# A change to a kernel

A Trainium2 kernel in raw Bass. Each change is traced through the code before it is run; then its result is given, and at the end why.

## The inputs

From the reference program:

~~~python
kernel_name = 'mk_xattn_ffn_d2_seqx_r8_5e05f7'
~~~

The reference program's inputs, by name, type and shape:

~~~text
x: float32 [128, 64, 128]
ctx_1024: float32 [128, 64, 128]
mask_BxS2_bf0: bool [128, 64]
L0_xattn_Wq: float32 [128, 128]
L0_xattn_bq: float32 [128]
L0_xattn_Wk: float32 [128, 128]
L0_xattn_bk: float32 [128]
L0_xattn_Wv: float32 [128, 128]
L0_xattn_bv: float32 [128]
L0_xattn_Wo: float32 [128, 128]
L0_xattn_bo: float32 [128]
L0_ffn_norm_scale: float32 [128]
L0_ffn_gate_w: float32 [32, 128]
L0_ffn_gate_b: float32 [32]
L0_ffn_w1: float32 [32, 256, 128]
L0_ffn_b1: float32 [32, 256]
L0_ffn_w2: float32 [32, 128, 128]
L0_ffn_b2: float32 [32, 128]
L1_xattn_Wq: float32 [128, 128]
L1_xattn_bq: float32 [128]
L1_xattn_Wk: float32 [128, 128]
L1_xattn_bk: float32 [128]
L1_xattn_Wv: float32 [128, 128]
L1_xattn_bv: float32 [128]
L1_xattn_Wo: float32 [128, 128]
L1_xattn_bo: float32 [128]
L1_ffn_gate_w: float32 [8, 128]
L1_ffn_w1: float32 [8, 352, 128]
L1_ffn_w3: float32 [8, 352, 128]
L1_ffn_w2: float32 [8, 128, 352]
~~~

## The kernel

This version passes the check below. Parts that the changes do not touch are left out, as marked.

~~~python
from contextlib import ExitStack
from functools import partial
import concourse.bass as bass
from concourse import mybir
F32 = mybir.dt.float32
BF16 = mybir.dt.bfloat16
F16 = mybir.dt.float16
I32 = mybir.dt.int32
U32 = mybir.dt.uint32
U8 = mybir.dt.uint8
ALU = mybir.AluOpType
ACT = mybir.ActivationFunctionType
AX = mybir.AxisListType
P = 128
B, S, D = 128, 64, 128
HEADS = 16
HD = D // HEADS
TOKENS = B * S
TILES = TOKENS // P
ITERS = TILES // 2
UNITS = 4
# ... lines 22 to 24 left out
E0, K0, F0 = 32, 4, 128
# ... lines 26 to 28 left out
SLOT_TILES = [TOKENS * K0 // P + E0, TOKENS * K1 // P + 2 * E1]
# ... lines 30 to 36 left out
class Step:
    def __init__(self, m, c, base=0):
        self.m, self.c, self.base = m, c, base
        self.n = m * 2 + c
        self.half = m + c // 2
        self.par = c % 2
        self.g = self.n + base
    def at(self, k):
        return Step(self.m, self.c + k, self.base)
    def first(self, k):
        return isinstance(self.g, int) and self.g < k
class Quad(Step):
    def __init__(self, m4, c, base=0):
# ... lines 50 to 53 left out
    def at(self, k):
        return Quad(self.m4, self.c + k, self.base)
class Oct(Step):
    def __init__(self, m8, c, base=0):
# ... lines 58 to 62 left out
    def at(self, k):
        return Oct(self.m8, self.c + k, self.base)
def hold(eng, sem, value):
    eng.wait_ge(sem, value)
    eng.nop(nofuse=True)
def build(nc, a, out, ts, ys, bias_parts):
    with ExitStack() as ctx:
        def sb(name, shape, dt=F32):
            return ctx.enter_context(nc.sbuf_tensor(name, shape, dt))
        def sem(name):
            return ctx.enter_context(nc.semaphore(name))
        bank = [ctx.enter_context(nc.psum_tensor(f"bank{i}", [P, 512], F32)) for i in range(8)]
        X = sb("X", [P, TILES, D])
# ... lines 76 to 84 left out
        ident = sb("ident", [P, P])
        head_of = sb("head_of", [P, 4])
        before = sb("before", [P, P], BF16)
        ones_b = sb("ones_b", [P, P], BF16)
# ... lines 89 to 98 left out
        bo3 = [sb(f"bo3_{q}", [P, D], BF16) for q in range(2)]
# ... lines 100 to 107 left out
        def carve(width, dt=F32):
            lo = place[0]
            place[0] += width if dt in (F32, I32, U32) else (width + 1) // 2
            assert place[0] <= ARENA, place[0]
            v = arena[:, lo:place[0]]
            return v if dt == F32 else v.bitcast(dt)
# ... lines 114 to 116 left out
        def carve2(width, dt=F32):
            return [carve(width, dt) for _ in range(2)]
# ... lines 119 to 139 left out
        with nc.Block() as block:
# ... lines 141 to 178 left out
            def _(dve):
# ... lines 180 to 198 left out
                nc.vector.tensor_scalar(mask_rows[:].rearrange("b i s -> b (i s)"), mask_u8, MASKED, None,
                                        ALU.mult).then_inc(setup_dve, 1)
                dve.wait_ge(bv_wo, 1)
                nc.vector.tensor_tensor(bo_f.rearrange("p (l d) -> p l d", l=2),
                                        bank[0][:, 0:2 * D].rearrange("p (l d) -> p l d", l=2), bias_r[:],
                                        ALU.add).then_inc(bo_split, 1)
# ... lines 205 to 216 left out
                for c in (1, 2):
                    dve.wait_ge(bo_split, 5 + 2 * c)
                    for q in range(2):
                        nc.vector.scalar_tensor_tensor(bo3[q][:], bo_p[c][:, q * D:(q + 1) * D], ident[:, c:c + 1],
                                                       bo3[q][:], ALU.mult, ALU.add).then_inc(bo_split, 1)
# ... lines 222 to 234 left out
                pool.wait_ge(setup_pool, 2)
        x_rows = a["x"].rearrange("b s d -> (b s) d").rearrange("(i p) d -> p i d", p=P)
        ctx_rows = a["ctx_1024"].rearrange("b s d -> (b s) d").rearrange("(i p) d -> p i d", p=P)
        ts_rows = ts.rearrange("(i p) d -> p i d", p=P)
        ys_rows = ys.rearrange("(g c p) d -> g p c d", c=GROUP, p=P)
# ... lines 240 to 252 stand in the diff
            ctx_t = carve2(2 * D)
            xn = carve2(2 * D)
            CX = carve2(4 * D)
            QKs = carve2(4 * D)
            Qt, Kt = [v[:, 0:2 * D] for v in QKs], [v[:, 2 * D:4 * D] for v in QKs]
            QKe, QKr = (carve(4 * D), carve(4 * D)) if layer else (None, None)
            Kbd, Qbd = carve2(1024), carve2(1024)
            Mk = None if layer else carve2(2 * S, BF16)
            mxT = carve(2 * P)
            Pt = [carve(512) for _ in range(UNITS)]
            rec = carve(2 * D)
            aoT = carve2(2 * D)
# ... lines 265 to 273 stand in the diff
            gw = gate_w[:, E0:E0 + E1] if layer else gate_w[:, 0:E0]
            U_, O_, R_, M_, P_ = bank[0:4], bank[4], bank[5], bank[6], bank[7]
            base = layer * ITERS
            def tiles(buf, i):
                return buf[:, bass.ds(i.n * 2, 2), :]
            def bodies(eng, body):
                at = lambda n: body(Step(0, n, base), lambda k: 0 <= n + k < ITERS)
                for n in range(-4, 4):
                    at(n)
# ... lines 283 to 289 stand in the diff
                def _(sp):
                    def load(i):
                        q = i.par
                        if not i.first(2):
                            sp.wait_ge(s["cx_psum"], i.g - 1)
                        if not layer:
                            sp.dma_start(tiles(X, i), x_rows[:, bass.ds(i.n * 2, 2), :]).then_inc(x_in[q], 16)
                        sp.dma_start(ctx_t[q].rearrange("p (i d) -> p i d", i=2),
                                     ctx_rows[:, bass.ds(i.n * 2, 2), :]).then_inc(ctx_in[q], 16)
                    def store(i):
                        sp.wait_ge(s["t_ready"], i.g + 1)
# ... lines 301 to 307 left out
                    with sp.Fori(STORE_LAG // 2, ITERS // 2) as m:
                        for c in range(2):
                            load(Step(m, c, base))
                            store(Step(m, c - STORE_LAG, base))
                    for n in range(ITERS - STORE_LAG, ITERS):
                        store(Step(0, n, base))
                    for q in range(2):
                        sp.wait_ge(t_stored[q], 16 * (ITERS + base) // 2)
                    if layer:
# ... lines 317 to 334 stand in the diff
                            hold(pool, s["moments_a"], i.g + 1)
                            nc.gpsimd.tensor_scalar(ve, small["mv_a"][i.par].rearrange("p (i c) -> p i c", i=2)[:, :, 1],
                                                    EPS, None, ALU.add).then_inc(s["eps_a"], 1)
                        pool.wait_ge(s["eps_a"], i.g + 1)
                        nc.gpsimd.tensor_tensor(rs, ve, power[:, 0:2], ALU.pow).then_inc(s["rstd_a"], 1)
                    def spread(i, dst, src, done):
                        nc.gpsimd.tensor_tensor(
# ... lines 342 to 344 left out
                            ALU.mult).then_inc(s[done], 1)
                    def scale_outputs(i):
# ... lines 347 to 350 left out
                        w = 2 if layer else 4
                        if not layer:
                            hold(pool, s["moments_r"], i.g + 1)
                            nc.gpsimd.tensor_scalar(ve[:, 2:4], var, 1.0 + EPS, EPS * EPS, ALU.mult, ALU.add)
                            nc.gpsimd.tensor_scalar(ve[:, 0:2], var, EPS, None, ALU.add).then_inc(s["pool_r"], 1)
                            nc.gpsimd.tensor_scalar(nm, mean, -1.0, None, ALU.mult).then_inc(s["mean_r"], 1)
                        pool.wait_ge(s["pool_r"], i.g + 1)
                        nc.gpsimd.tensor_tensor(rs[:, 0:w], ve[:, 0:w], power[:, 0:w], ALU.pow).then_inc(s["mean_r"], 1)
                        pool.wait_ge(s["mean_r"], i.g * 2 + 2)
                        last = nc.gpsimd.tensor_tensor(
                            small["mm"][q][:, 0:w].rearrange("p (c i) -> p c i", i=2),
                            rs[:, 0:w].rearrange("p (c i) -> p c i", i=2),
                            nm.unsqueeze(1).broadcast_to([P, w // 2, 2]), ALU.mult)
                        if not layer:
                            last = nc.gpsimd.tensor_scalar(small["rs1"][q], rs[:, 0:2], 1.0, None, ALU.add)
                        last.then_inc(s["rstd_r"], 1)
                    def keep_top(i):
                        hold(pool, s["chosen"], i.g + 1)
                        nc.gpsimd.tensor_copy(tiles(top, i), tp[i.par].rearrange("p (i e) -> p i e", i=2))
                        nc.gpsimd.tensor_copy(tiles(top_at, i), ta[i.par].rearrange("p (i e) -> p i e", i=2)
                                              ).then_inc(s["top_kept"], 1)
                    def body(i, on):
                        ex, nx, pp, p3 = i.at(2), i.at(1), i.at(-2), i.at(-3)
# ... lines 374 to 377 left out
                        if on(1):
                            if not nx.first(2):
                                pool.wait_ge(s["t_psum"], (nx.g - 1) * UNITS)
                            pool.nop(nofuse=True)
                            nc.gpsimd.tensor_copy(Mk[nx.par].rearrange("p (i s) -> p i s", i=2),
                                                  tiles(mask_rows, nx)).then_inc(s["mask_here"], 1)
                            pool.wait_ge(s["keys"], nx.n + 1)
                            spread(nx, Kbd, Kt, "kbd")
                            pool.wait_ge(s["queries"], nx.n + 1)
# ... lines 387 to 410 stand in the diff
                def _(dve):
                    def stats(i, st, mv, stats_sem, moments_sem):
                        q = i.par
                        for j in range(2):
                            nc.vector.bn_stats(st[q][:, 6 * j:6 * j + 6],
                                               X[:, bass.ds(i.n * 2 + j, 1), :].rearrange("p i d -> p (i d)")
                                               ).then_inc(s[stats_sem], 1)
                        hold(dve, s[stats_sem], i.g * 2 + 2)
                        for j in range(2):
                            last = nc.vector.bn_aggr(mv[q][:, 2 * j:2 * j + 2], st[q][:, 6 * j:6 * j + 6])
                        last.then_inc(s[moments_sem], 1)
                        if layer:
                            hold(dve, s[moments_sem], i.g + 1)
                            moments = mv[q].rearrange("p (i c) -> p i c", i=2)
                            if mv is small["mv_r"]:
                                nc.vector.tensor_scalar(small["nm"][q], moments[:, :, 0], -1.0, None, ALU.mult
                                                        ).then_inc(s["mean_r"], 1)
# ... lines 428 to 433 stand in the diff
                            last = nc.vector.tensor_scalar(
                                dst[q][:, j * D:(j + 1) * D],
                                X[:, bass.ds(i.n * 2 + j, 1), :].rearrange("p i d -> p (i d)"),
                                mv[q][:, 2 * j:2 * j + 1], rs[q][:, j:j + 1], ALU.subtract, ALU.mult)
                        return last
                    def score_unit(i, r):
                        g4 = i.g * UNITS
                        dve.wait_ge(s["score_psum"], g4 + r + 1)
                        nc.vector.tensor_reduce(mx[:].rearrange("p (w c) -> p w c", w=2)[:, :, 32 * r:32 * r + 4],
                                                U_[r][:, :].rearrange("p (w j k) -> p w j k", w=2, j=4), AX.X, ALU.max
                                                ).then_inc(s["score_max"], 1)
                    def max_rows(i):
                        dve.wait_ge(s["mx_psum"], i.g + 1)
                        nc.vector.tensor_copy(mxT, R_[:, 0:2 * P]).then_inc(s["mx_here"], 1)
                    def read_logits(i):
                        dve.wait_ge(s["gate_psum"], i.g + 1)
                        src = R_[:, 0:2 * n_e].rearrange("p (i e) -> p i e", i=2)
                        q = i.par
                        dst = lg[q][:, 0:2 * n_e].rearrange("p (i e) -> p i e", i=2)
                        if layer:
                            nc.vector.tensor_copy(dst, src).then_inc(s["logits"], 1)
                        else:
                            nc.vector.tensor_tensor(dst, src, gate_b[:].unsqueeze(1).broadcast_to([P, 2, E0]),
                                                    ALU.add).then_inc(s["logits"], 1)
                    def choose(i):
                        q = i.par
                        if not i.first(2):
                            dve.wait_ge(s["top_kept"], i.g - 1)
                        hold(dve, s["logits"], i.g + 1)
                        for j in range(2):
                            nc.vector.max(tp[q][:, 8 * j:8 * j + 8], lg[q][:, j * n_e:(j + 1) * n_e]
                                          ).then_inc(s["top8"], 1)
                        hold(dve, s["top8"], i.g * 2 + 2)
                        for j in range(2):
                            last = nc.vector.max_index(ta[q][:, 8 * j:8 * j + 8], tp[q][:, 8 * j:8 * j + 8],
                                                       lg[q][:, j * n_e:(j + 1) * n_e])
                        last.then_inc(s["chosen"], 1)
                    def divide(i):
                        q = i.par
                        dve.wait_ge(s["o_psum"], i.g + 1)
                        nc.vector.reciprocal(rec, O_[:, 2 * D:4 * D]).then_inc(s["o_recip"], 1)
                        dve.wait_ge(s["o_recip"], i.g + 1)
                        nc.vector.tensor_tensor(aoT[q], O_[:, 0:2 * D], rec, ALU.mult).then_inc(s["o_normed"], 1)
                    def weigh(i, buf, src, b0, b1, tab, done):
                        for h, b in ((0, b0), (1, b1)):
                            at = slice(h * 2 * D, (h + 1) * 2 * D)
                            last = nc.vector.scalar_tensor_tensor(
                                buf[:, at].rearrange("p (b s) -> p b s", s=S),
                                src[:, at].rearrange("p (b s) -> p b s", s=S), b,
                                tab[:].unsqueeze(1).broadcast_to([P, 4, S]), ALU.add, ALU.mult)
                        last.then_inc(s[done], 1)
                    def rotate(i):
                        dve.wait_ge(s["rot_psum"], i.n + 1)
# ... lines 487 to 499 stand in the diff
                                score_unit(i, r)
# ... lines 501 to 528 stand in the diff
                        act.wait_ge(s["t_psum"], i.g * UNITS + r + 1)
                        nc.scalar.activation(Pt[r], U_[r][:, :], ACT.Exp, scale=SCALE).then_inc(s["probs"], 1)
                    def projections(i):
                        if layer:
                            act.wait_ge(s["rope"], i.n + 1)
                            for dst, src, done in ((Kbd, Kt, "kbd"), (Qbd, Qt, "qbd")):
                                for j in range(4):
                                    last = nc.scalar.activation(
                                        dst[i.par].rearrange("p (b j k) -> p b j k", b=4, j=4)[:, :, j, :],
                                        src[i.par].rearrange("p (b k) -> p b k", b=4), ACT.Copy,
                                        scale=head_of[:, j:j + 1])
                                last.then_inc(s[done], 1)
                        else:
                            act.wait_ge(s["qk_psum"], i.n + 1)
                            nc.scalar.activation(Kt[i.par], P_[:, 2 * D:4 * D], ACT.Identity, bias=bk
                                                 ).then_inc(s["keys"], 1)
                            nc.scalar.activation(Qt[i.par], P_[:, 0:2 * D], ACT.Identity, bias=bq
                                                 ).then_inc(s["queries"], 1)
                    def place_values(i):
                        act.wait_ge(s["v_psum"], i.g + 1)
# ... lines 549 to 555 left out
                        last.then_inc(s["vbd"], 1)
                    def expert_rows(i):
                        q = i.par
                        act.wait_ge(s["rstd_r"], i.g + 1)
                        if not i.first(2):
                            act.wait_ge(t_stored[q], 16 * (i.half + base // 2))
                            act.wait_ge(s["tt_psum"], i.g - 1)
                        act.nop(nofuse=True)
                        mm, rs = small["mm"][q], small["rs_r"][q]
                        c = 0 if layer else 2
                        for j in range(2):
                            last = nc.scalar.activation(
                                t[q][:, j * D:(j + 1) * D],
                                X[:, bass.ds(i.n * 2 + j, 1), :].rearrange("p i d -> p (i d)"), ACT.Identity,
                                bias=mm[:, c + j:c + j + 1], scale=rs[:, c + j:c + j + 1])
                        last.then_inc(s["t_ready"], 1)
                    def add_normalised(i):
                        q = i.par
                        act.wait_ge(s["t_ready"], i.g + 1)
                        act.nop(nofuse=True)
                        for j in range(2):
# ... lines 577 to 602 stand in the diff
                    tiles_rb = [(r, b) for b in range(2) for r in range(UNITS)]
                    def scores(i):
                        pe.wait_ge(s["kbd"], i.g + 1)
                        pe.wait_ge(s["rope"] if layer else s["queries"], i.n + 1)
                        if not i.first(1):
                            pe.wait_ge(s["probs"], i.g * UNITS)
                        if not layer:
                            pe.wait_ge(s["mask_here"], i.n + 1)
# ... lines 611 to 630 left out
                    def maxima(i):
                        pe.wait_ge(s["score_max"], (i.g + 1) * UNITS)
                        for w in range(2):
                            last = nc.tensor.transpose(R_[:, w * P:(w + 1) * P], mx[:, w * P:(w + 1) * P], ident[:])
                        last.then_inc(s["mx_psum"], 1)
                    def turned(i):
# ... lines 637 to 663 left out
                    def values(i):
                        pe.wait_ge(s["vbd"], i.g + 1)
                        pe.wait_ge(s["probs"], (i.g + 1) * UNITS)
                        if not i.first(1):
                            pe.wait_ge(s["o_normed"], i.g)
# ... lines 669 to 685 left out
                    def inputs(i):
                        q = i.par
                        pe.wait_ge(ctx_in[q], (i.half + i.base // 2 + 1) * 16)
                        pe.wait_ge(s["normed"], i.g + 1)
                        for w in range(2):
                            nc.tensor.transpose(M_[:, w * P:(w + 1) * P], ctx_t[q][:, w * P:(w + 1) * P], ident[:])
                        for w in range(2):
                            last = nc.tensor.transpose(M_[:, (2 + w) * P:(3 + w) * P],
                                                       xn[q][:, w * P:(w + 1) * P], ident[:])
                        last.then_inc(s["cx_psum"], 1)
                    def projections(i, out_, wq, wk, done):
# ... lines 697 to 704 stand in the diff
                            values(pv)
                        if on(1):
                            pe.wait_ge(s["cx"], nx.g + 1)
# ... lines 708 to 766 stand in the diff
        ranks = sem("ranks")
        expo = sem("expo")
        at_least = sem("at_least")
        owner = sem("owner")
        slot_iota = sem("slot_iota")
# ... lines 772 to 914 left out
        def invert(layer):
# ... lines 916 to 929 left out
            with nc.Block() as block:
# ... lines 931 to 981 left out
                def _(act):
# ... lines 983 to 986 left out
                    for n in range(PAIRS):
# ... lines 988 to 991 left out
                        for j in range(2):
                            at = (2 * n + j) % QUARTER
                            last = nc.scalar.activation(
                                by_id[c].rearrange("p (i k s) -> p i k s", i=2, k=K)[:, j, :, :],
                                hot_low[c].rearrange("p (i s k) -> p i k s", i=2, k=K)[:, j, :, :], ACT.Copy,
                                scale=ids[:, at:at + 1])
# ... lines 998 to 1066 left out
        def gather_and_store(block, XE, YE, groups, base, final=None):
# ... lines 1068 to 1092 left out
            def _(pool):
# ... lines 1094 to 1096 left out
                def gather(i, j):
# ... lines 1098 to 1170 left out
        def experts0():
# ... lines 1172 to 1180 left out
            with nc.Block() as block:
                gather_and_store(block, XE, YE, groups, 0)
                @block.tensor
                def _(pe):
                    held = [ctx.enter_context(pe.register(f"experts{q}")) for q in range(2)]
                    def hidden(i, half, own):
# ... lines 1187 to 1191 left out
                        for c in (2 * half, 2 * half + 1):
                            x_e = own[c]
                            h = H_[2 * i.par + half][:, 256 * (c % 2):256 * (c % 2) + 256]
                            nc.tensor.matmul(h, ones_b[:], b12[:, bass.ds(x_e, 1), 0:256], start=True, stop=False,
                                             skip_group_check=True)
# ... lines 1197 to 1199 left out
                    def body(i, ahead, main, behind):
                        nx, pv = i.at(1), i.at(-1)
# ... lines 1202 to 1219 left out
                        if behind:
# ... lines 1221 to 1224 left out
                            for c in range(GROUP):
# ... lines 1226 to 1229 left out
                                last = nc.tensor.matmul(y, AT[pv.par][:, c * P:(c + 1) * P],
                                                        W0b[:, bass.ds(x_e, 1), :], start=False, stop=True,
                                                        skip_group_check=True)
# ... lines 1233 to 1235 left out
                def _(act):
                    def body(i, ahead, main, behind):
                        nx, pv = i.at(1), i.at(-1)
# ... lines 1239 to 1249 left out
                def _(dve):
# ... lines 1251 to 1263 left out
                    def body(i, ahead, main, behind):
                        nx, pv = i.at(1), i.at(-1)
# ... lines 1266 to 1432 left out
        def finish():
            place[0] = 0
            gb, gi, res = final_buffers()
# ... lines 1436 to 1458 left out
def kernel(**inputs):
# ... lines 1460 to 1468 left out
    half = np.arange(D).reshape(HEADS, 2, HD // 2)[:, ::-1].reshape(-1)
# ... lines 1470 to 1501 left out
    ts = nc.dram_tensor("expert_rows", (TOKENS, ROW), F32, kind="Internal").ap()
    ys = nc.dram_tensor("slot_results", (SLOT_TILES[0] * P, D), F32, kind="Internal").ap()
# ... lines 1504 to 1507 left out
~~~

## The check

Each version is built for the chip and then run in the instruction-level simulator with its race detector on. The run must end, and the outputs must be finite and agree with the reference within bounds. A version can fail by a data race, a semaphore race, a deadlock, NaN or inf, wrong values, a read of memory that it has not written, or a refusal by the build. The simulator fills memory that was never written with NaN and refuses most reads of bytes that still belong to an earlier tile.

## Change 1, to the kernel above

~~~diff
--- before.py
+++ after.py
@@ -240,13 +240,13 @@
         x_in = [sem(f"x_in{q}") for q in range(2)]
         ctx_in = [sem(f"ctx_in{q}") for q in range(2)]
         t_stored = [sem(f"t_stored{q}") for q in range(2)]
-        summed_in = [[sem(f"summed_in{k}_{q}") for q in range(2)] for k in range(K0)]
+        gathered = [sem(f"gathered{q}") for q in range(2)]
         weights_out = sem("weights_out")
         names = ("stats_a", "moments_a", "eps_a", "rstd_a", "normed", "cx_psum", "cx", "v_psum", "vbd", "qk_psum",
                  "qk", "rot_psum", "rot", "keys", "queries", "rope", "kbd", "qbd", "score_psum", "score_max", "mx_psum",
                  "mx_here", "t_psum", "probs", "o_psum", "o_recip", "o_normed", "wo_psum",
                  "added", "stats_r", "moments_r", "pool_r", "rstd_r", "mean_r", "t_ready", "tt_psum", "tt",
-                 "gate_psum", "logits", "top8", "chosen", "top_kept", "neg_mean", "mask_here")
+                 "gate_psum", "logits", "top8", "chosen", "top_kept", "row_sum", "combined", "mask_here", "mean_a")
         s = {n: sem(n) for n in names}
         def attention(layer):
             place[0] = 0
@@ -265,9 +265,12 @@
             t = carve2(2 * D)
             tT = carve2(2 * D)
             lg, tp, ta = carve2(2 * (E1 if layer else E0)), carve2(16), carve2(16, U32)
-            small = {n: carve2(w) for n, w in (("st_a", 12), ("mv_a", 4), ("ve_a", 2), ("rs_a", 2), ("st_r", 12),
+            small = {n: carve2(w) for n, w in (("st_a", 12), ("mv_a", 4), ("ve_a", 2), ("rs_a", 2), ("mm_a", 2), ("st_r", 12),
                                                ("mv_r", 4), ("ve_r", 4), ("rs_r", 4), ("nm", 2), ("mm", 4),
                                                ("rs1", 2))}
+            gb = carve2(2 * K0 * D) if layer else None
+            rows_sum = carve(2 * D) if layer else None
+            late = 3 if layer else 2
             wq, wk, wv, wo = (Wm[:, 4 * layer + n, :] for n in range(4))
             bq, bk = bias_t[:, 2 * layer:2 * layer + 1], bias_t[:, 2 * layer + 1:2 * layer + 2]
             n_e = E1 if layer else E0
@@ -283,7 +286,7 @@
                 with eng.Fori(2, (ITERS - 4) // 2) as m:
                     for c in range(2):
                         body(Step(m, c, base), lambda k: True)
-                for n in range(ITERS - 4, ITERS + 3):
+                for n in range(ITERS - 4, ITERS + 4):
                     at(n)
             with nc.Block() as block:
                 @block.sync
@@ -317,18 +320,15 @@
                         sp.wait_ge(expert_in, 64)
                 @block.gpsimd
                 def _(pool):
-                    def sum_rows(i, k):
-                        if k > 0:
-                            hold(pool, summed_in[k - 1][i.par], (i.half + 1) * 32)
-                        if k == K0 - 1 and i.n >= 2:
-                            hold(pool, summed_in[k][i.par], i.half * 32)
+                    def gather(i, k):
+                        if k == 0 and i.n >= 2:
+                            hold(pool, s["combined"], i.n - 1)
                         for j in range(2):
-                            at = i.n * 2 + j
+                            at, to = i.n * 2 + j, (j * K0 + k) * D
                             nc.gpsimd.indirect_dma_start(
-                                out=X[:, at:at + 1, :].rearrange("p i d -> p (i d)"), out_offset=None, in_=ys,
+                                out=gb[i.par][:, to:to + D], out_offset=None, in_=ys,
                                 in_offset=bass.IndirectOffsetOnAxis(ap=slot[:, at, k:k + 1], axis=0),
-                                compute_op=ALU.add,
-                            ).then_inc(summed_in[k][i.par], 16)
+                            ).then_inc(gathered[i.par], 16)
                     def scale_inputs(i):
                         ve, rs = small["ve_a"][i.par], small["rs_a"][i.par]
                         if not layer:
@@ -387,24 +387,24 @@
                             spread(nx, Qbd, Qt, "qbd")
                         if on(-3):
                             keep_top(p3)
-                    def body_with_sums(i, on):
+                    def body_with_gathers(i, on):
                         if on(5):
-                            sum_rows(i.at(5), 0)
+                            gather(i.at(5), 0)
                         if on(-2):
                             scale_outputs(i.at(-2))
-                        if on(4):
-                            sum_rows(i.at(4), 2)
-                        if on(2):
-                            scale_inputs(i.at(2))
-                        if on(-3):
-                            keep_top(i.at(-3))
                         if on(5):
-                            sum_rows(i.at(5), 1)
-                        if on(4):
-                            sum_rows(i.at(4), 3)
+                            gather(i.at(5), 1)
+                        if on(3):
+                            scale_inputs(i.at(3))
+                        if on(5):
+                            gather(i.at(5), 2)
+                        if on(-4):
+                            keep_top(i.at(-4))
+                        if on(5):
+                            gather(i.at(5), 3)
                     if layer:
-                        for n in range(-5, ITERS + 3):
-                            body_with_sums(Step(0, n, base), lambda k: 0 <= n + k < ITERS)
+                        for n in range(-5, ITERS + 4):
+                            body_with_gathers(Step(0, n, base), lambda k: 0 <= n + k < ITERS)
                     else:
                         bodies(pool, body)
                 @block.vector
@@ -428,6 +428,23 @@
                             nc.vector.tensor_scalar((small["ve_r"] if mv is small["mv_r"] else small["ve_a"])[q][:, 0:2],
                                                     moments[:, :, 1], EPS, None, ALU.add
                                                     ).then_inc(s["pool_r" if mv is small["mv_r"] else "eps_a"], 1)
+                    def combine(i):
+                        q = i.par
+                        hold(dve, gathered[q], (i.half + 1) * 16 * 2 * K0)
+                        nc.vector.tensor_reduce(rows_sum.rearrange("p (i d) -> p i d", i=2),
+                                                gb[q].rearrange("p (i k d) -> p i d k", i=2, k=K0), AX.X, ALU.add
+                                                ).then_inc(s["row_sum"], 1)
+                        hold(dve, s["row_sum"], i.n + 1)
+                        nc.vector.tensor_tensor(tiles(X, i), tiles(X, i), rows_sum.rearrange("p (i d) -> p i d", i=2),
+                                                ALU.add).then_inc(s["combined"], 1)
+                    def offsets(i):
+                        q = i.par
+                        dve.wait_ge(s["rstd_a"], i.g + 1)
+                        for j in range(2):
+                            last = nc.vector.tensor_scalar(
+                                small["mm_a"][q][:, j:j + 1], small["mv_a"][q][:, 2 * j:2 * j + 1],
+                                small["rs_a"][q][:, j:j + 1], -1.0, ALU.mult, ALU.mult)
+                        last.then_inc(s["mean_a"], 1)
                     def normalise(i, dst, mv, rs):
                         q = i.par
                         for j in range(2):
@@ -487,13 +504,17 @@
                         weigh(i, QKr, M_, bias_t[:, 4:5], bias_t[:, 5:6], sin, "rot")
                         dve.wait_ge(s["rot"], i.n + 1)
                         nc.vector.tensor_tensor(QKs[i.par], QKe, QKr, ALU.add).then_inc(s["rope"], 1)
+                    def add_output(i):
+                        hold(dve, s["wo_psum"], i.g + 1)
+                        nc.vector.tensor_tensor(tiles(X, i), R_[:, 0:2 * D].rearrange("p (i d) -> p i d", i=2),
+                                                tiles(X, i), ALU.add).then_inc(s["added"], 1)
+                    def output_stats(i):
+                        hold(dve, s["added"], i.g + 1)
+                        stats(i, small["st_r"], small["mv_r"], "stats_r", "moments_r")
                     def body(i, on):
-                        ex, nx, pv, pp = i.at(2), i.at(1), i.at(-1), i.at(-2)
+                        ex, pv, pp = i.at(2), i.at(-1), i.at(-2)
                         if on(2):
-                            if layer:
-                                hold(dve, summed_in[K0 - 1][ex.par], (ex.half + 1) * 32)
-                            else:
-                                hold(dve, x_in[ex.par], (ex.half + 1) * 16)
+                            hold(dve, x_in[ex.par], (ex.half + 1) * 16)
                             stats(ex, small["st_a"], small["mv_a"], "stats_a", "moments_a")
                         if on(0):
                             for r in range(UNITS):
@@ -501,28 +522,47 @@
                             max_rows(i)
                         if on(-1):
                             divide(pv)
-                        if layer and on(1):
+                        if on(2):
+                            offsets(ex)
+                        if on(-1):
+                            add_output(pv)
+                        if on(-2):
+                            read_logits(pp)
+                        if on(-1):
+                            output_stats(pv)
+                        if on(-2):
+                            choose(pp)
+                    def body_with_sums(i, on):
+                        ex, nx, pv, p3 = i.at(2), i.at(1), i.at(-1), i.at(-3)
+                        if on(3):
+                            hold(dve, s["combined"], i.at(3).n + 1)
+                            stats(i.at(3), small["st_a"], small["mv_a"], "stats_a", "moments_a")
+                        if on(0):
+                            for r in range(UNITS):
+                                score_unit(i, r)
+                            max_rows(i)
+                        if on(-1):
+                            divide(pv)
+                        if on(1):
                             dve.wait_ge(s["qk_psum"], nx.g + 1)
                             if not (isinstance(nx.n, int) and nx.n < 1):
                                 dve.wait_ge(s["rope"], nx.n)
                             weigh(nx, QKe, P_, bq, bk, cos, "qk")
-                        if layer and on(1):
                             rotate(nx)
+                        if on(-3):
+                            read_logits(p3)
                         if on(2):
                             hold(dve, s["rstd_a"], ex.g + 1)
                             normalise(ex, xn, small["mv_a"], small["rs_a"]).then_inc(s["normed"], 1)
                         if on(-1):
-                            hold(dve, s["wo_psum"], pv.g + 1)
-                            nc.vector.tensor_tensor(tiles(X, pv), R_[:, 0:2 * D].rearrange("p (i d) -> p i d", i=2),
-                                                    tiles(X, pv), ALU.add).then_inc(s["added"], 1)
-                        if on(-2):
-                            read_logits(pp)
+                            add_output(pv)
+                        if on(-3):
+                            choose(p3)
                         if on(-1):
-                            hold(dve, s["added"], pv.g + 1)
-                            stats(pv, small["st_r"], small["mv_r"], "stats_r", "moments_r")
-                        if on(-2):
-                            choose(pp)
-                    bodies(dve, body)
+                            output_stats(pv)
+                        if on(4):
+                            combine(i.at(4))
+                    bodies(dve, body_with_sums if layer else body)
                 @block.scalar
                 def _(act):
                     def exps(i, r):
@@ -577,26 +617,38 @@
                             xt = X[:, bass.ds(i.n * 2 + j, 1), :].rearrange("p i d -> p (i d)")
                             nc.scalar.activation(xt, xt, ACT.Identity, bias=small["mm"][q][:, j:j + 1],
                                                  scale=small["rs1"][q][:, j:j + 1])
+                    def normalise(i):
+                        q = i.par
+                        act.wait_ge(s["mean_a"], i.g + 1)
+                        act.nop(nofuse=True)
+                        for j in range(2):
+                            last = nc.scalar.activation(
+                                xn[q][:, j * D:(j + 1) * D],
+                                X[:, bass.ds(i.n * 2 + j, 1), :].rearrange("p i d -> p (i d)"), ACT.Identity,
+                                bias=small["mm_a"][q][:, j:j + 1], scale=small["rs_a"][q][:, j:j + 1])
+                        last.then_inc(s["normed"], 1)
                     def body(i, on):
-                        nx, pp = i.at(1), i.at(-2)
+                        ex, nx, old = i.at(2), i.at(1), i.at(-late)
                         if on(1):
                             act.wait_ge(s["cx_psum"], nx.g + 1)
                             nc.scalar.activation(CX[nx.par], M_[:, :], ACT.Copy).then_inc(s["cx"], 1)
                         if on(0):
                             place_values(i)
-                        if on(-2):
-                            expert_rows(pp)
-                            act.wait_ge(s["tt_psum"], pp.g + 1)
-                            nc.scalar.activation(tT[pp.par], M_[:, 0:2 * D], ACT.Copy).then_inc(s["tt"], 1)
+                        if on(-late):
+                            expert_rows(old)
+                            act.wait_ge(s["tt_psum"], old.g + 1)
+                            nc.scalar.activation(tT[old.par], M_[:, 0:2 * D], ACT.Copy).then_inc(s["tt"], 1)
                         if on(1) and not layer:
                             projections(nx)
-                        if on(-2) and not layer:
-                            add_normalised(pp)
+                        if on(-late) and not layer:
+                            add_normalised(old)
                         if on(0):
                             for r in range(UNITS):
                                 exps(i, r)
                         if on(1) and layer:
                             projections(nx)
+                        if on(2) and not layer:
+                            normalise(ex)
                     bodies(act, body)
                 @block.tensor
                 def _(pe):
@@ -697,8 +749,73 @@
                         nc.tensor.matmul(out_[:, 0:2 * D], wq, CX[i.par][:, 2 * D:4 * D], start=True, stop=True)
                         nc.tensor.matmul(out_[:, 2 * D:4 * D], wk, CX[i.par][:, 0:2 * D], start=True, stop=True
                                          ).then_inc(done, 1)
+                    def next_values(i):
+                        pe.wait_ge(s["qk"] if layer else s["queries"], i.n + 1)
+                        for b in range(4):
+                            for u in range(2):
+                                last = nc.tensor.matmul(P_[64 * u:64 * u + 64, b * P:(b + 1) * P],
+                                                        CX[i.par][:, b * S:(b + 1) * S], wv, start=True, stop=True)
+                        last.then_inc(s["v_psum"], 1)
+                    def output(i):
+                        pe.wait_ge(s["o_normed"], i.g + 1)
+                        nc.tensor.matmul(R_[:, 0:2 * D].rearrange("p (w d) -> p w d", w=2), ones_b[:],
+                                         bo3[layer][:].unsqueeze(1).broadcast_to([P, 2, D]), start=True, stop=False,
+                                         skip_group_check=True)
+                        for w in range(2):
+                            last = nc.tensor.matmul(R_[:, w * P:(w + 1) * P],
+                                                    aoT[i.par][:, w * P:(w + 1) * P], wo, start=False, stop=True,
+                                                    skip_group_check=True)
+                        last.then_inc(s["wo_psum"], 1)
+                    def rows_turned(i):
+                        pe.wait_ge(s["t_ready"], i.g + 1)
+                        for w in range(2):
+                            last = nc.tensor.transpose(M_[:, w * P:(w + 1) * P],
+                                                       t[i.par][:, w * P:(w + 1) * P], ident[:])
+                        last.then_inc(s["tt_psum"], 1)
+                    def gate(i):
+                        pe.wait_ge(s["tt"], i.g + 1)
+                        for w in range(2):
+                            last = nc.tensor.matmul(R_[:, w * n_e:(w + 1) * n_e],
+                                                    tT[i.par][:, w * P:(w + 1) * P], gw, start=True, stop=True)
+                        last.then_inc(s["gate_psum"], 1)
                     def body(i, on):
-                        ex, nx, pv, pp = (i.at(k) for k in (2, 1, -1, -2))
+                        nx, pv, pp = (i.at(k) for k in (1, -1, -2))
+                        if on(0):
+                            scores(i)
+                        if on(1):
+                            if on(-3):
+                                pe.wait_ge(s["tt"], pp.g)
+                            inputs(nx)
+                        if on(-1):
+                            values(pv)
+                        if on(1):
+                            pe.wait_ge(s["cx"], nx.g + 1)
+                            if on(0):
+                                pe.wait_ge(s["vbd"], i.g + 1)
+                            projections(nx, P_, wq, wk, s["qk_psum"])
+                        if on(-2):
+                            rows_turned(pp)
+                        if on(0):
+                            if on(-3):
+                                pe.wait_ge(s["logits"], pp.g)
+                            elif on(-1):
+                                pe.wait_ge(s["added"], pv.g)
+                            maxima(i)
+                            turned(i)
+                        if on(-1):
+                            if not on(0) and on(-3):
+                                pe.wait_ge(s["logits"], pp.g)
+                            output(pv)
+                        if on(1):
+                            next_values(nx)
+                        if on(-2):
+                            if on(-1):
+                                pe.wait_ge(s["added"], pv.g + 1)
+                            else:
+                                pe.wait_ge(s["logits"], pp.g)
+                            gate(pp)
+                    def body_with_rotation(i, on):
+                        ex, nx, pv, p3 = (i.at(k) for k in (2, 1, -1, -3))
                         if on(0):
                             scores(i)
                         if on(-1):
@@ -708,59 +825,32 @@
                             if on(0):
                                 pe.wait_ge(s["vbd"], i.g + 1)
                             projections(nx, P_, wq, wk, s["qk_psum"])
+                        if on(-3):
+                            rows_turned(p3)
                         if on(-2):
-                            pe.wait_ge(s["t_ready"], pp.g + 1)
-                            for w in range(2):
-                                last = nc.tensor.transpose(M_[:, w * P:(w + 1) * P],
-                                                           t[pp.par][:, w * P:(w + 1) * P], ident[:])
-                            last.then_inc(s["tt_psum"], 1)
+                            pe.wait_ge(s["added"], pv.g)
                         if on(0):
-                            if on(-3):
-                                pe.wait_ge(s["logits"], pp.g)
-                            elif on(-1):
-                                pe.wait_ge(s["added"], pv.g)
                             maxima(i)
                             turned(i)
-                        if layer and on(1):
-                            if on(-2):
-                                pe.wait_ge(s["tt"], pp.g + 1)
+                        if on(1):
+                            if on(-3):
+                                pe.wait_ge(s["tt"], p3.g + 1)
                             projections(nx, M_, Wm[:, 8, :], Wm[:, 9, :], s["rot_psum"])
+                        if on(-3):
+                            if not on(-2):
+                                pe.wait_ge(s["logits"], p3.g)
+                            gate(p3)
                         if on(1):
-                            pe.wait_ge(s["qk"] if layer else s["queries"], nx.n + 1)
-                            for b in range(4):
-                                for u in range(2):
-                                    last = nc.tensor.matmul(P_[64 * u:64 * u + 64, b * P:(b + 1) * P],
-                                                            CX[nx.par][:, b * S:(b + 1) * S], wv, start=True, stop=True)
-                            last.then_inc(s["v_psum"], 1)
+                            next_values(nx)
                         if on(-1):
-                            pe.wait_ge(s["o_normed"], pv.g + 1)
-                            if not on(0) and on(-3):
-                                pe.wait_ge(s["logits"], pp.g)
-                            nc.tensor.matmul(R_[:, 0:2 * D].rearrange("p (w d) -> p w d", w=2), ones_b[:],
-                                             bo3[layer][:].unsqueeze(1).broadcast_to([P, 2, D]), start=True, stop=False,
-                                             skip_group_check=True)
-                            for w in range(2):
-                                last = nc.tensor.matmul(R_[:, w * P:(w + 1) * P],
-                                                        aoT[pv.par][:, w * P:(w + 1) * P], wo, start=False, stop=True,
-                                                        skip_group_check=True)
-                            last.then_inc(s["wo_psum"], 1)
-                        if on(-2):
-                            pe.wait_ge(s["tt"], pp.g + 1)
-                            if on(-1):
-                                pe.wait_ge(s["added"], pv.g + 1)
-                            else:
-                                pe.wait_ge(s["logits"], pp.g)
-                            for w in range(2):
-                                last = nc.tensor.matmul(R_[:, w * n_e:(w + 1) * n_e],
-                                                        tT[pp.par][:, w * P:(w + 1) * P], gw, start=True, stop=True)
-                            last.then_inc(s["gate_psum"], 1)
+                            if on(-3):
+                                pe.wait_ge(s["logits"], p3.g + 1)
+                            output(pv)
                         if on(2):
-                            if layer and on(1):
+                            if on(1):
                                 pe.wait_ge(s["rot"], nx.n + 1)
-                            elif on(-2):
-                                pe.wait_ge(s["tt"], pp.g + 1)
                             inputs(ex)
-                    bodies(pe, body)
+                    bodies(pe, body_with_rotation if layer else body)
         chain = sem("chain")
         chained = [0]
         hot = sem("hot")
~~~

### Trace

1. Hunks in order.
   - Semaphores: `summed_in` (8) and `neg_mean` go; `gathered` (2), `row_sum`, `combined` and `mean_a` come.
   - Arena: `mm_a`, and for layer 1 `gb` (2 × 1024 fp32) and `rows_sum` (256 fp32); `late` is 3 or 2.
   - `bodies` runs to ITERS + 3 inclusive.
   - Pool: accumulating DMAs into `X` become plain gathers into `gb`; layer 1 `scale_inputs` is at +3, `keep_top` at -4.
   - DVE: `combine`, `offsets`, and two bodies. Layer 0 loses its `normalise`.
   - ACT: `normalise` for layer 0; `expert_rows` at `-late`.
   - PE: two bodies. Layer 0 `inputs` moves from +2 at the end to +1 early; layer 1 turns rows and gates at -3. Banks `M_`, `P_` and `R_` are affected.

2. Trip counts. TOKENS = 8192, TILES = 64, ITERS = 32. `bodies` runs n = -4..3, then m = 2..13 (n = 4..27), then n = 28..35. In the Fori every stage is on: n+4 reaches 31 at most and n-3 is at least 1. `combine(0)` runs at n = -4 and `combine(31)` at n = 27. The -3 stages end at n = 34. Pool in layer 1 is unrolled over -5..35, so `gather(0)` and `keep_top(31)` both exist.

3. Does `gathered` count correctly? Each step issues K0 × 2 = 8 DMAs of 16, so 128. `combine` waits `(half + 1) * 16 * 2 * K0`: 128 for step 0, 256 for step 2, 2048 for step 30. The Trainium skill's DMA page warns that DMAs sharing a semaphore can fill an early threshold. The total here requires all eight. Step i issues only after `hold(pool, s["combined"], i.n - 1)`, meaning `combine(i-2)` has read `gb` and passed its wait. Neither a semaphore race nor an overwrite of `gb` follows.

4. Operands of `combine`. `gb` is viewed as [P, 2, 128, 4] and reduced along X into [P, 2, 128], all fp32 in SBUF. `score_unit` reduces an operand of the same rank. All 1024 columns are written: `to = (j * K0 + k) * D` covers 0..1023. `hold` on `row_sum` orders the same-engine read of `rows_sum`, and `hold` on `combined` precedes `stats`. `X` had x plus four rows added before, and receives the same now.

5. Layer 1 cycle through Pool? Pool body n waits for `combine(n+3)`, in DVE body n-1. That combine needs gathers from Pool body n-2. DVE body n needs `rstd_a` of n+2 from Pool body n-1, whose `eps_a` comes from DVE body n-1. `choose(n-3)` needs `keep_top(n-5)`, Pool body n-1, which needs `choose(n-5)`, DVE body n-2. `scale_outputs(n-2)` needs `output_stats` of DVE body n-1. Every edge goes to an earlier point.

6. Layer 0, ACT `normalise`. `offsets(n+2)` waits `rstd_a`, which follows `moments_a`, so both of its inputs are complete. The result is -mean·rstd, and ACT forms rstd·x - mean·rstd, as the ScalarE page's func(scale·in + bias) requires. ACT waits `mean_a`, which also covers `rs_a` and the DMA into `X`.

7. Can Pool or DVE overwrite `rs_a`/`mm_a` of step i while ACT `normalise(i)` reads them? For i = 0 the rewrite comes in body 0 for step 2. Pool body -1 waited `keys` ≥ 1, and ACT increments that after `normalise(0)` of ACT body -2. `offsets(2)` follows `rstd_a` = 3, so it follows too. Mid-run, DVE body n begins after `max_rows(n-1)`, after PE `maxima(n-1)`, after `inputs(n)`, which waited `normed`. Closed. `xn` is rewritten after ACT waited `cx_psum` for n+1, later on PE than `inputs(n)`.

8. Layer 0 `M_`. `inputs(n+1)` waits `tt` ≥ n-2, covering rows n-3, the last data there. At n = 1 and 2 no rows were turned, and the previous inputs were waited through `cx`. `rows_turned(n-2)` follows the wait on `cx` of n+1. At n = 31, body 30's `cx` wait covers it, and `gate(28)` there waited `tt`. At n = 32 and 33 the preceding `gate` waited `tt`.

9. Layer 0 `R_`. `maxima(n)` waits `logits` ≥ n-2. `output(n-1)` waits `o_normed`, which DVE gives after `max_rows(n)`; at n = 32 `logits` ≥ 30 is added. `gate(n-2)` waits `added` ≥ n, or at n = 33 `logits` ≥ 31. DVE's order (divide, add, read logits) matches PE's.

10. Layer 0 deadlock? PE `inputs(n+1)` needs ACT body n-1 to finish `exps(n-1)` and then `normalise(n+1)`. Those need `turned(n-1)` and `offsets(n+1)`. The latter follows `divide(n-2)`, whose values PE issued early in body n-1. Pool lines 374 to 377 are left out, so the exact place of `scale_inputs` is not printed; its wait is `moments_a`, from the start of DVE body n.

11. Layer 1 `M_`. `rows_turned(n-3)` follows `cx` of n+1. The rotation projection waits `tt` of n-3, and `inputs(n+2)` waits `rot` of n+1. Body 30 writes the rotation of 31 without a later `rot` wait. Does body 31 overwrite it too early? `scores(31)` waits `rope` ≥ 32, which follows `rot`. Closed.

12. Layer 1 `R_`. `maxima(n)` waits `added` ≥ `pv.g`, so `output(n-2)` has been read. `gate(n-3)` comes after `turned(n)`; its body is left out, and it consumes `mxT`, which `mx_here` announces. `output(n-1)` waits `logits` ≥ `p3.g + 1`. The tail: n = 32 waits added of 30, n = 33 waits added of 31, n = 34 waits logits of 30. DVE reads logits before adding output, as PE writes them.

13. Does `late = 3` break the double-buffered `rs_r` and `mm`? Pool body n rewrites the pair last read by ACT `expert_rows(n-4)`, now in ACT body n-1. Pool waits `pool_r` of n-2, after `add_output(n-2)`, after PE `output(n-2)`. In PE body n-1 that follows `gate(n-4)`, which waited `tt` of n-4, incremented after `expert_rows(n-4)`. Ordered by this chain. `nm` and `ve_r` follow the same chain.

14. Stores. STORE_LAG is not printed. The former layer 0 schedule loads x for DVE body n before `t_ready` can arrive too late, so a lag of at least 4 is implied. With 4, layer 1's load of n+2 needs `t_ready` of n+1-4 = n-3, in ACT body n. PE's `inputs(n+2)` is last in PE body n, after `gate(n-3)` already waited for those rows. With 6 it is looser, and the store of i-2 then needs only `inputs(i+2)`, already past.

15. Space. Layer 1 grows by 2304 + 4 fp32, about 9 KiB. ARENA is not printed, so its assert cannot be evaluated. Remaining uses of the removed names in omitted lines cannot be seen either.

16. Weighing. No printed line yields a fault. The riskiest new access is Pool's rewrite of `rs_r` and `mm` against the later `expert_rows`, closed by `pe.wait_ge(s["tt"], i.g + 1)` in `gate` ahead of `output`. The arena size is the residual risk. The forecast is a pass.

Verdict before the run: it passes the check (chance of passing: 80 in 100).

### Result

The version failed with a semaphore race.

~~~text
SemaphoreRace: DVE (I-8745) increments semaphore 151:mean_r from 66 to 67 and is not ordered after Pool (I-7571)'s wait for it >= 66, which can be met by Pool (I-7569) (incremented it to 66) and also by this update: on hardware the wait may pass after either.
~~~

## Trying a fix

DVE's increment of `mean_r` from 66 to 67 is unordered against Pool's wait for 66. In layer 1 each step adds one from DVE's `nm` and one from Pool's pow, so `i.g * 2 + 2` is 66 at g = 32; DVE's 67 belongs to g = 33. Before, DVE body n held `rstd_a` of n+2, which Pool gave after `scale_outputs(n-2)`, and only then ran the output statistics of n-1. The change moves Pool's `scale_inputs` to +3, so that hold now proves only `scale_outputs(n-3)`. The increment for n-1 must again follow Pool's wait for n-2. `rstd_r` comes after that wait, so DVE can wait for count `i.g` just before `nm`. Among printed waits, `pool_r` and `eps_a` have one producing engine per layer and need nothing.

~~~diff
--- before.py
+++ after.py
@@ -424,4 +424,5 @@
                             moments = mv[q].rearrange("p (i c) -> p i c", i=2)
                             if mv is small["mv_r"]:
+                                dve.wait_ge(s["rstd_r"], i.g)
                                 nc.vector.tensor_scalar(small["nm"][q], moments[:, :, 0], -1.0, None, ALU.mult
                                                         ).then_inc(s["mean_r"], 1)
~~~

Pool raises `rstd_r` to 33 only after its wait for 66, so the increment to 67 now follows it, and likewise at each later step. No cycle appears: DVE body n waits for `scale_outputs(n-2)`, whose preceding gather needs `combine(n+3)` from DVE body n-1, and Pool's earlier waits reach back at least as far. No count or space changes. A second fault in the reordered layer 1, hidden so far, is the main risk. Chance of passing: 84 in 100.

The patched version passed the check.

The pass confirms that making DVE's `nm` increment follow Pool's signal on `rstd_r` closes the reported race and that no second fault shows in the simulator; the patched version was not run on a chip. It cures the fault, at the price of the overlap between that `nm` write and Pool's `scale_outputs` of the step before. Another place to mend is the counter: separate semaphores for DVE's and Pool's increments would need no such wait. The argument above that no cycle appears could not see lines 347 to 350, at the head of `scale_outputs`; for those it rests on the run.

## Why change 1 failed

The rule behind the message decides: an increment that could meet a wait must be ordered after it, or after the increments that the wait counted. Here it was ordered after neither, because one of the counted increments is Pool's own `ALU.pow` write. The fix's sentence that the increment must follow Pool's wait is stricter than the rule: following the increment of `ALU.pow` would also be enough.

The earlier `rstd_a` hold was not the only cover. DVE's `read_logits(pp)` stood before `stats(pv, ...)`, and those logits follow `tt`, which follows `expert_rows`, which waits for `rstd_r`. PE also waited for `tt` of `pp` before the output matmul of `pv` wherever the rotation of `nx` ran. The change moved all of these by one step: rows, gate and logits to -3, and `scale_inputs` to +3. The move of `scale_inputs` alone would have left the logits path in place.

Harm on a chip is unclear. An early pass lets the multiply issue before `pow` has completed. The Trainium skill's GPSIMD page describes stale reads across different cores, and here the operands cover the same partitions.

The trace in hindsight. Step 1 listed only new and removed semaphores and left out `mean_r`, whose lines the diff does not edit. It also gave no line to the move of `read_logits` from `pp` to `p3`. Step 5 had the needed fact, that `rstd_a` of n+2 now comes from Pool body n-1, but used it only to look for a cycle.

Step 13 tested buffer reuse at a distance of two steps, which holds. The shared counter had to be tested at a distance of one. The printed `.then_inc(s["mean_r"], 1)` on both DVE and Pool, beside `pool.wait_ge(s["mean_r"], i.g * 2 + 2)`, was enough to ask for it. Step 16's claim that no printed line yields a fault was therefore false.

Step 14 also inferred a value of STORE_LAG from supposed timing, which the printed lines do not establish.

To carry over. When a pipeline stage is moved one step later, list the semaphores that two engines increment, and check that the next step's increment is still ordered after this step's wait, or after all the increments which that wait counts, even where neither line is edited.
